# A change to a kernel

A Trainium2 kernel in raw Bass. Each change is traced through the code before it is run; then its result is given, and at the end why.

## The inputs

From the reference program:

~~~python
kernel_name = 'mk_conv_seq_d2_conv_nchw192_914bc8'
~~~

The reference program's inputs, by name, type and shape:

~~~text
x: float32 [8, 192, 64, 64]
L0_conv_ln_w: float32 [192]
L0_conv_ln_b: float32 [192]
L0_conv_in_proj_w: float32 [384, 192]
L0_conv_conv_w: float32 [192, 1, 3, 3]
L0_conv_conv_b: float32 [192]
L0_conv_x_proj_w: float32 [4, 20, 192]
L0_conv_dt_proj_w: float32 [4, 192, 12]
L0_conv_dt_proj_b: float32 [4, 192]
L0_conv_A_log: float32 [4, 192, 4]
L0_conv_Ds: float32 [4, 192]
L0_conv_out_norm_w: float32 [192]
L0_conv_out_norm_b: float32 [192]
L0_conv_out_proj_w: float32 [192, 192]
L1_conv_g_w: float32 [96, 192]
L1_conv_g_b: float32 [96]
L1_conv_theta_w: float32 [96, 192]
L1_conv_theta_b: float32 [96]
L1_conv_phi_w: float32 [96, 192]
L1_conv_phi_b: float32 [96]
L1_conv_W_w: float32 [192, 96]
L1_conv_W_b: float32 [192]
~~~

## The kernel

This version passes the check below. Parts that the changes do not touch are left out, as marked.

~~~python
from contextlib import ExitStack
import numpy as np
import concourse.bass as bass
from concourse import mybir
F32 = mybir.dt.float32
F32R = mybir.dt.float32r
ALU = mybir.AluOpType
ACT = mybir.ActivationFunctionType
AX = mybir.AxisListType
B, C, HH, WW = 8, 192, 64, 64
L = HH * WW
P = 128
R = C - P
NS, RANK, K = 4, 12, 4
O = 96
T = 512
NCH = L // T
RPC = T // WW
NX = RANK + 2 * NS
NT = NS + NS // 2
NP = NT // 2
LO = 32
PW = WW + 2
G = K * NCH
MT = L // P
MP = MT // 2
NU = 4 * NCH
ALOG_MAX = 85.0
V_LNW, V_LNB, V_CB, V_DS, V_ONW, V_ONB, V_WB = 0, 2, 4, 6, 14, 16, 18
V_A, V_TAP, V_TB, V_PB, NV = 20, 44, 62, 63, 64
def build(nc, nb, x, vec, w_in, w_x, w_dt, sel, fold, ident, w_out, w_att, gb, w_w, out):
# ... lines 32 to 34 left out
    with ctx:
        def sb(name, shape, dt=F32, where=ctx):
            return where.enter_context(nc.sbuf_tensor(name, shape, dt))
        def sem(name):
            return ctx.enter_context(nc.semaphore(name))
        pad0 = sb("pad0", [P, PW * PW])
        pad1 = sb("pad1", [P, PW * PW])
        gate = sb("gate", [P, 2, L])
# ... lines 43 to 70 left out
        ones = sb("ones", [P, P])
        padi = [pad0[:, :].rearrange("p (h w) -> p h w", w=PW), pad1[:, :].rearrange("p (h w) -> p h w", w=PW)]
        Y = [pad0, pad1]
        def chunk(t, c, order, lo=0, hi=P):
            if order == 0:
                return t[lo:hi, bass.ds(c * T, T)].rearrange("p (a b) -> p a b", b=WW)
            return t[lo:hi, 0:L].rearrange("p (h w) -> p w h", w=WW)[:, bass.ds(c * RPC, RPC), :]
        def flat(ap):
            return ap.rearrange("p (a b) -> p a b", b=WW)
# ... lines 80 to 89 left out
        db = sb("db", [R, T], where=lnx)
        sqa = sb("sqa", [P, T], where=lnx)
        sqb = sb("sqb", [R, T], where=lnx)
        lnv = sb("lnv", [P, T], where=lnx)
        rstd = sb("rstd", [P, T], where=lnx)
# ... lines 95 to 97 left out
        ob = sb("ob", [R, T], where=lnx)
        yt = sb("yt", [R, 2, T], where=lnx)
        phf = sb("phf", [O, T], where=lnx)
        zs = sb("zs", [P, 2, T], where=lnx)
# ... lines 102 to 127 left out
        ps = ctx.enter_context(nc.psum_tensor("ps", [P, 8, T], F32))
        rows = [nc.dram_tensor(f"rows{i}", [NS, T], F32, kind="Internal").ap() for i in range(2)]
# ... lines 130 to 133 left out
        def barrier(eng, b, n):
            eng.sem_inc(mark, 1)
            eng.drain().then_inc(stage_done, 1)
            eng.wait_ge(stage_done, b * (5 * stages) + (5 * (n + 1) + 5))
            eng.sem_inc(mark, 1)
        S = {n: sem(n) for n in (
            "consts_set", "dsum_set", "borders_set", "scan_set", "att_set", "thc_set", "mx_link",
            "x_loaded0", "x_loaded1", "x_free", "mean_ready", "dev_ready", "sq_ready", "var_ready", "rstd_ready",
            "scaled", "norm_ready", "z_ready", "xc_ready", "zs_ready", "gate_ready", "tap_ready",
            "conv_link", "conv_ready", "cs_ready", "u_ready",
            "xdbl_ready", "xd_ready", "xhi_ready", "xlo_ready", "dtpre_ready", "soft_ready", "res_ready", "sp_ready",
            "dt_ready", "du_ready", "dA_ready", "rows_saved", "b_loaded0", "b_loaded1", "cbc_ready", "dbu_ready", "scan_link",
            "hc_ready", "summed", "y0_added", "y1_added", "zero_h",
            "yt_ready", "mix_link", "gated_ready", "mixed", "x1_ready", "phi_ready", "phf_ready", "phh_ready", "phl_ready",
            "gt_ready", "gth_ready", "gtl_ready",
            "theta_ready", "thf_ready", "thh_ready", "thl_ready", "top_ready", "top_read", "nmx_ready", "shift_ready",
# ... lines 150 to 152 left out
        LOADS = [(vecs[:, :], vec), (win0[:, :], w_in[0:P]), (win1[:, :], w_in[P:C]), (wx0[:, :], w_x[0:P]), (wx1[:, :], w_x[P:2 * P]),
                 (wdt[:, :], w_dt), (foldw[:, :], fold), (eye[:, :], ident), (wo0[:, :], w_out[0:P]), (wo1[:, :], w_out[P:C]),
                 (wa0[:, :], w_att[0:P]), (wa1[:, :], w_att[P:C]), (gbr[:, :], gb), (ww[:, :], w_w), (gate[0:64, 0, 0:12 * P], sel)]
        NL = 16 * len(LOADS)
        def run_chunks(eng, b, body):
            def place(k, n):
                k, n = k + n // NCH, n % NCH
                return (k, n if k < 2 else NCH - 1 - n) if 0 <= k < K else None
            for k in range(K):
                for n in range(NCH):
                    body(k, n % 2, b * G + (k * NCH + n), place(k, n - 1), place(k, n), place(k, n + 1), place(k, n + 2))
        def run_project(eng, step):
            step(-1, 1, "n")
            step(0, 0, "np")
            step(1, 1, "np")
            step(2, 0, "npc")
            with eng.Fori(0, (NCH - 4) // 2) as cc:
                for e in range(2):
                    step(cc * 2 + (3 + e), (3 + e) % 2, "npcu")
            step(NCH - 1, 1, "pcu")
            step(NCH, 0, "cu")
            step(NCH + 1, 1, "cu")
            step(NCH + 2, 0, "u")
        def run_mix(eng, step):
            step(-1, 1, "n")
            step(0, 0, "np")
            with eng.Fori(0, (NCH - 4) // 2) as cc:
                for e in range(2):
                    step(cc * 2 + (1 + e), (1 + e) % 2, "np")
            step(NCH - 3, 1, "np")
            step(NCH - 2, 0, "np")
            step(NCH - 1, 1, "p")
        def run_attend(eng, attend):
            attend(0, 0, False, True)
            with eng.Fori(0, (NCH - 2) // 2) as cc:
                for e in range(2):
                    attend(cc * 2 + (1 + e), (1 + e) % 2, True, True)
            attend(NCH - 1, 1, True, False)
        TOPS = [0] + [2] * 7 + [3] * 6 + [0] * 2
        FIRST_TOP = [sum(TOPS[:m]) for m in range(MP)]
        assert sum(TOPS) == NU
        LAG = 2
        DEN_AT, RB_AT, WY_AT, WR_AT = 3, 4, 7, 9
        @block.sync
        def _(sp):
            for dst, src in LOADS:
                sp.dma_start(dst, src).then_inc(s_load, 16)
            sp.wait_ge(s_load, NL)
            barrier(sp, 0, -1)
            with sp.Fori(0, nb) as b:
                def loads(n):
                    with sp.Fori(0, NCH // 2) as cc:
                        for q in range(2):
                            i = (b * 2 + n) * NCH + cc * 2 + q
                            sp.wait_ge(S["x_free"], i + 1)
                            sl = bass.ds((cc * 2 + q) * T, T)
                            sp.dma_start(xa[:, q, :], xr[b, 0:P, sl]).then_inc(S[f"x_loaded{q}"], 16)
                            sp.dma_start(xb[:, q, :], xr[b, P:C, sl]).then_inc(S[f"x_loaded{q}"], 16)
                loads(0)
                barrier(sp, b, 0)
                def body(k, par, g, before, now, nxt, after):
                    sp.wait_ge(S["xd_ready"], g + 1)
                    sp.wait_ge(S["dbu_ready"], g * NP + 1)
                    sp.dma_start(rows[par], xd[RANK:RANK + NS, :]).then_inc(S["rows_saved"], 16)
                    sp.wait_ge(S["rows_saved"], g * 16 + 32)
                    whole = rows[par].rearrange("n t -> (n t)").unsqueeze(0).to_broadcast([P, NS * T])
                    sp.dma_start(bs[par][:, 0:2, :, :].rearrange("p q e t -> p (q e t)"), whole).then_inc(S[f"b_loaded{par}"], 16)
                    for half in range(2):
                        part = rows[par].rearrange("(e w) t -> w e t", w=2)[half:half + 1].to_broadcast([R, 2, T])
                        sp.dma_start(bs[par][half * R:half * R + R, 2, :, :], part).then_inc(S[f"b_loaded{par}"], 16)
                run_chunks(sp, b, body)
                barrier(sp, b, 1)
                loads(1)
                barrier(sp, b, 2)
                with sp.Fori(0, NCH) as c:
                    sp.wait_ge(S["fin_ready"], (b * NCH + c) * 2 + 4)
                    sl = bass.ds(c * T, T)
                    sp.dma_start(outr[b, 0:P, sl], fa[:, 0, :]).then_inc(S["out_stored"], 16)
                    sp.dma_start(outr[b, P:C, sl], fa[0:R, 1, :]).then_inc(S["out_stored"], 16)
                sp.wait_ge(S["out_stored"], b * (32 * NCH) + (32 * NCH + 32))
                barrier(sp, b, 3)
        @block.tensor
        def _(pe):
            mm = pe.matmul
            barrier(pe, 0, -1)
            def keep_clock(bank, n):
                for _ in range(n if bank else 0):
                    mm(ps[:, bank, :], selr[:, 0:P], selr[:, 0:T], start=True, stop=True)
            def mean_of(bank, a, r, s, spare):
                mm(ps[:, bank, :], avg[:, :], a, start=True, stop=False)
                keep_clock(spare, 1)
                mm(ps[:, bank, :], avg[0:R, :], r, start=False, stop=True).then_inc(S[s], 1)
                keep_clock(spare, 1)
            with pe.Fori(0, nb) as b:
                def two(bank, part):
                    w0 = slice(part * P, part * P + P)
                    mm(ps[:, bank, :], win0[:, w0], na[:, :], start=True, stop=False)
                    keep_clock(7, 1)
                    m = mm(ps[:, bank, :], win1[:, w0], nb_[:, :], start=False, stop=True)
                    return m
                def step(c, par, which):
                    i, j = b * NCH + c, b * NCH + (c + 1)
                    n = (b * 2) * NCH + (c + 1)
                    q = 1 - par
                    if "n" in which:
                        pe.wait_ge(S[f"x_loaded{q}"], (b * 2) * (16 * NCH) + (c + 1 - q) * 16 + 32)
                        mean_of(0, xa[:, q, :], xb[:, q, :], "mean_ready", 6)
                    if "p" in which:
                        pe.wait_ge(S["norm_ready"], i * 2 + 4)
                        pe.wait_ge(S["gate_ready"], i + 1)
                        two(4, 2)
                        keep_clock(6, 1)
                        two(5, 3).then_inc(S["z_ready"], 1)
                        keep_clock(6, 1)
                    if "n" in which:
                        pe.wait_ge(S["sq_ready"], n * 2 + 2)
                        mean_of(1, sqa[:, :], sqb[:, :], "var_ready", 6)
                    if "p" in which:
                        pe.wait_ge(S["tap_ready"], i * 2 + 2)
                        two(2, 0)
                        keep_clock(6, 1)
                        two(3, 1).then_inc(S["xc_ready"], 1)
                        keep_clock(6, 1)
                run_project(pe, step)
                barrier(pe, b, 0)
                def xdbl(k, c, g):
                    pe.wait_ge(S["xlo_ready"], g + 1)
                    order = k % 2
                    mm(flat(ps[0:64, 0, :]), wx0[:, k * 64:k * 64 + 64], chunk(u[:, 0], c, order), start=True, stop=False,
                       skip_group_check=True)
                    mm(flat(ps[0:64, 0, :]), wx1[:, k * 64:k * 64 + 64], chunk(u[:, 1], c, order), start=False,
                       stop=True, skip_group_check=True).then_inc(S["xdbl_ready"], 1)
                def dtproj(k, g):
                    pe.wait_ge(S["xd_ready"], g + 1)
                    pe.wait_ge(S["dt_ready"], g + 1)
                    for r in range(2):
                        m = mm(ps[:, 6 + r, :], wdt[:, (2 * k + r) * P:(2 * k + r + 1) * P], xd[:, :],
                               start=True, stop=True)
                    m.then_inc(S["dtpre_ready"], 1)
                def spread(q, par):
                    for e in range(2):
                        j = 2 * q + e
                        m = mm(ps[:, 4 + e, :], selr[:, j * P:(j + 1) * P], xhl[par][:, :], start=True, stop=True)
                    m.then_inc(S["cbc_ready"], 1)
                def sum_first(k, c, g):
                    pe.wait_ge(S["y0_added"], g + 1)
                    y = chunk((u[:, 0] if k == 0 else pad0), c, k % 2)
                    mm(flat(ps[:, 1, :]), (skip0 if k == 0 else eye)[:, :], y, start=True, stop=False)
                    pe.wait_ge(S["hc_ready"], g * NP + 4)
                    for e in range(2):
                        m = mm(ps[:, 1, :], eye[:, :], hc[:, 0, e, :], start=False, stop=False)
                    m.then_inc(S["summed"], 1)
                def sum_second(g):
                    pe.wait_ge(S["hc_ready"], g * NP + 5)
                    for e in range(2):
                        m = mm(ps[:, 1, :], eye[:, :], hc[:, 1, e, :], start=False, stop=(e == 1))
                    m.then_inc(S["summed"], 1)
                def sum_rest(k, c, g):
                    pe.wait_ge(S["y1_added"], g + 1)
                    pe.sem_inc(mark, 1)
                    y = chunk((u[:, 1] if k == 0 else pad1), c, k % 2, R, P)
                    mm(flat(ps[R:P, 0, :]), skip1[R:P, :] if k == 0 else eye[R:P, R:P], y, start=True, stop=False,
                       skip_group_check=True)
                    pe.wait_ge(S["hc_ready"], g * NP + 6)
                    for e in range(2):
                        m = mm(ps[R:P, 0, :], foldw[:, :], hc[:, 2, e, :], start=False, stop=(e == 1),
                               skip_group_check=True)
                    m.then_inc(S["summed"], 1)
                def body(k, par, g, before, now, nxt, after):
                    for q in range(NP):
                        s = g * NP + q
                        pe.wait_ge(S["hc_ready"], s + 3)
                        spread(q, par)
                        if q == 0 and after:
                            xdbl(*after, g + 2)
                        if q == 0 and before:
                            sum_second(g - 1)
                        if q == 1 and before:
                            sum_rest(*before, g - 1)
                        if q == 1 and after:
                            dtproj(after[0], g + 2)
                        if q == 2:
                            sum_first(*now, g)
                g_0 = b * G
                xdbl(0, 0, g_0)
                dtproj(0, g_0)
                xdbl(0, 1, g_0 + 1)
                dtproj(0, g_0 + 1)
                run_chunks(pe, b, body)
                sum_second(g_0 + G - 1)
                sum_rest(K - 1, 0, g_0 + G - 1)
                barrier(pe, b, 1)
                i_0 = b * NCH
                def theta_of(xa_, xb_):
                    mm(ps[0:O, 7, :], wa0[:, 0:O], xa_, start=True, stop=False)
                    mm(ps[0:O, 7, :], wa1[:, 0:O], xb_, start=False, stop=True).then_inc(S["theta_ready"], 1)
                def top(j, i, par, t, m, bank):
                    if j == 0:
                        pe.wait_ge(S["thh_ready"], i + 1)
                    pe.wait_ge(S["top_read"], i * NU + (j + 1))
                    mm(ps[:, bank, :], thc[par][0][0:O, t * P:(t + 1) * P], phh[0:O, bass.ds(m * T, T)],
                       start=True, stop=True).then_inc(S["top_ready"], 1)
                def early_top(c, t):
                    m = c - 1
                    if t == 0:
                        pe.wait_ge(S["phh_ready"], i_0 + c)
                        pe.wait_ge(S["thh_ready"], i_0 + 1)
                    pe.wait_ge(S["top_read"], i_0 * NU + m * 4 + (t + 1))
                    mm(ps[:, 6 + t % 2, :], thc[0][0][0:O, t * P:(t + 1) * P], phh[0:O, bass.ds(m * T, T)],
                       start=True, stop=True).then_inc(S["top_ready"], 1)
                def step(c, par, which):
                    i, j = b * NCH + c, b * NCH + (c + 1)
                    n = (b * 2 + 1) * NCH + (c + 1)
                    q = 1 - par
                    if "n" in which:
                        pe.wait_ge(S["yt_ready"], j + 1)
                        mean_of(0, pad0[:, bass.ds((c + 1) * T, T)], yt[:, q, :], "mean_ready", None)
                    if "p" in which:
                        pe.wait_ge(S["gated_ready"], i * 2 + 4)
                        for bank, lo, hi in ((2, 0, P), (3, P, C)):
                            mm(ps[0:hi - lo, bank, :], wo0[:, lo:hi], oa[:, :], start=True, stop=False)
                            m = mm(ps[0:hi - lo, bank, :], wo1[:, lo:hi], ob[:, :], start=False, stop=True)
                        m.then_inc(S["mixed"], 1)
                    if "n" in which:
                        pe.wait_ge(S["sq_ready"], n * 2 + 2)
                        mean_of(1, sqa[:, :], sqb[:, :], "var_ready", None)
                    early = "p" in which and not (isinstance(c, int) and c == 0)
                    if early:
                        early_top(c, 0)
                        early_top(c, 1)
                    if "p" in which:
                        pe.wait_ge(S["x1_ready"], i * 2 + 2)
                        pe.wait_ge(S["phl_ready"], i + 1)
                        mm(ps[0:O, 4, :], wa0[:, O:2 * O], na[:, :], start=True, stop=False)
                        mm(ps[0:O, 4, :], wa1[:, O:2 * O], nb_[:, :], start=False, stop=True)\
                            .then_inc(S["phi_ready"], 1)
                        if not early:
                            theta_of(na[:, :], nb_[:, :])
                        pe.wait_ge(S["gtl_ready"], i + 1)
                        for t in range(T // P):
                            dst = ps[:, 5, t * P:t * P + O]
                            mm(dst, na[:, t * P:(t + 1) * P], wa0[:, 2 * O:3 * O], start=True, stop=False)
                            mm(dst, nb_[:, t * P:(t + 1) * P], wa1[:, 2 * O:3 * O], start=False, stop=False)
                            m = mm(dst, ones[0:1, :], gbr[:, :], start=False, stop=True)
                        m.then_inc(S["gt_ready"], 1)
                    if early:
                        early_top(c, 2)
                        early_top(c, 3)
                run_mix(pe, step)
                barrier(pe, b, 2)
                def theta(c, i, before):
                    if before:
                        pe.wait_ge(S["fin_ready"], i * 2 - 2)
                    theta_of(pad0[:, bass.ds(c * T, T)], pad1[0:R, bass.ds(c * T, T)])
                def shift(i):
                    pe.wait_ge(S["nmx_ready"], i + 1)
                    for t in range(4):
                        q = mm(ps[O:O + 1, 7, t * P:(t + 1) * P], nmx[:, t:t + 1], eye[:, :], start=True, stop=True)
                    q.then_inc(S["shift_ready"], 1)
                def scores(mp, i, par):
                    s = i * MP + mp
                    if mp == 0:
                        pe.wait_ge(S["thc_ready"], i + 1)
                    pe.wait_ge(S["pf_ready"], s + 1)
                    for e in range(2):
                        m = 2 * mp + e
                        dst = ps[:, 2 * (mp % 2) + e, :]
                        kk = phh[:, m * P:(m + 1) * P]
                        mm(dst, kk, thc[par][0][:, :], start=True, stop=False)
                        mm(dst, phl[:, m * P:(m + 1) * P], thc[par][0][:, :], start=False, stop=False)
                        q = mm(dst, kk, thc[par][1][:, :], start=False, stop=True)
                    q.then_inc(S["st_ready"], 1)
                def weigh(mp, i):
                    s = i * MP + mp
                    pe.wait_ge(S["pl_ready"], s + 3)
                    if mp == 0:
                        pe.wait_ge(S["yraw_ready"], i + 1)
                    for e in range(2):
                        m = 2 * mp + e
                        dst = ps[0:O + 1, 4, :]
                        mm(dst, gth[:, m, :], ph[:, mp % 2, e, :], start=(m == 0), stop=False)
                        mm(dst, gtl[:, m, :], ph[:, mp % 2, e, :], start=False, stop=False)
                        q = mm(dst, gth[:, m, :], pl[:, mp % 2, e, :], start=False, stop=(m == MT - 1))
                    q.then_inc(S["pv_ready"], 1)
                def turn_den(i):
                    pe.wait_ge(S["yraw_ready"], i + 2)
                    for t in range(4):
                        q = mm(ps[:, 7, t:t + 1], yraw[O:O + 1, t * P:(t + 1) * P], ones[O:O + 1, 0:1],
                               start=True, stop=True)
                    q.then_inc(S["den_ready"], 1)
                def spread_den(i):
                    pe.wait_ge(S["rden_ready"], i + 1)
                    for t in range(4):
                        q = mm(ps[0:O, 7, t * P:(t + 1) * P], rbt[:, t, :], eye[:, :], start=True, stop=True)
                    q.then_inc(S["rb_ready"], 1)
                def output(i, part):
                    if part == 0:
                        pe.wait_ge(S["yn_ready"], i + 2)
                    else:
                        pe.wait_ge(S["fin_ready"], i * 2 + 3)
                    lo, hi = ((0, P), (P, C))[part]
                    mm(ps[0:hi - lo, 7, :], ww[:, lo:hi], yn[:, :], start=True, stop=True).then_inc(S["wy_ready"], 1)
                i_0 = b * NCH
                def attend(c, par, before, nxt):
                    i = i_0 + c
                    for mp in range(MP):
                        scores(mp, i, par)
                        if mp == 0 and nxt:
                            theta(c + 1, i + 1, before)
                        blocks = range(FIRST_TOP[mp], FIRST_TOP[mp] + TOPS[mp]) if nxt else ()
                        for j in blocks[:2]:
                            top(j, i + 1, 1 - par, j // (NU // 4), j % (NU // 4), 5 + j % 2)
                        if mp >= LAG:
                            weigh(mp - LAG, i)
                        elif before:
# ... lines 468 to 470 left out
                        if before:
# ... lines 472 to 479 left out
                            if mp == WR_AT:
                                output(i - 1, 1)
                        if nxt and mp == MP - 2:
                            if before:
                                pe.wait_ge(S["fin_ready"], i * 2 + 2)
# ... lines 485 to 498 left out
        def _(act):
            A = act.activation
# ... lines 501 to 506 left out
            with act.Fori(0, nb) as b:
                def squares(n):
                    act.wait_ge(S["dev_ready"], n * 2 + 2)
                    A(sqa[:, :], da[:, :], ACT.Square).then_inc(S["sq_ready"], 1)
                    A(sqb[:, :], db[:, :], ACT.Square).then_inc(S["sq_ready"], 1)
                def deviation(n):
                    act.wait_ge(S["var_ready"], n + 1)
                    A(lnv[:, :], ps[:, 1, :], ACT.Ln, bias=eps[:, :]).then_inc(S["rstd_ready"], 1)
                    act.wait_ge(S["rstd_ready"], n * 2 + 1)
                    A(rstd[:, :], lnv[:, :], ACT.Exp, scale=-0.5).then_inc(S["rstd_ready"], 1)
                def sigmoid(dst, src, name, at):
                    A(dst, src, ACT.Exp, scale=-1.0).then_inc(S[name], 1)
                    act.wait_ge(S[name], at + 1)
                    A(dst, dst, ACT.Ln, bias=1.0).then_inc(S[name], 1)
                    act.wait_ge(S[name], at + 2)
                    A(dst, dst, ACT.Exp, scale=-1.0).then_inc(S[name], 1)
                def step(c, par, which):
# ... lines 524 to 527 left out
                    if "u" in which:
                        w = b * NCH + (c - 3)
                        act.wait_ge(S["conv_ready"], w * 2 + 2)
                        act.wait_ge(S["u_ready"], w + 1)
                        sigmoid(cs[:, :, :], u[:, :, bass.ds((c - 3) * T, T)], "cs_ready", w * 3)
                    if "p" in which:
                        act.wait_ge(S["z_ready"], i + 1)
# ... lines 535 to 538 left out
                    if "p" in which:
                        act.wait_ge(S["xc_ready"], i + 1)
                        for r in range(2):
                            A(padi[r][:, bass.ds(c * RPC + 1, RPC), 1:1 + WW], flat(ps[:, 2 + r, :]), ACT.Copy)
                        for r in range(2):
                            A(u[:, r, bass.ds(c * T, T)], ps[:, 2 + r, :], ACT.Identity,
                              bias=vecs[:, V_CB + r:V_CB + r + 1],
                              scale=vecs[:, V_TAP + 9 * r + 4:V_TAP + 9 * r + 5]).then_inc(S["tap_ready"], 1)
# ... lines 547 to 549 left out
                def copy_xd(g):
                    act.wait_ge(S["xdbl_ready"], g + 1)
                    act.wait_ge(S["dtpre_ready"], g + 1)
                    act.wait_ge(S["rows_saved"], g * 16 + 16)
                    A(xd[0:NX, :], ps[0:NX, 0, :], ACT.Copy).then_inc(S["xd_ready"], 1)
                def copy_high(par, g):
                    act.wait_ge(S["cbc_ready"], g * NP + 1)
                    A(xhl[par][:, :], ps[0:64, 0, :], ACT.Copy).then_inc(S["xhi_ready"], 1)
                def soft_exp(g):
                    act.wait_ge(S["dtpre_ready"], g + 2)
                    A(za[:, :, :], ps[:, 6:8, :], ACT.Abs).then_inc(S["soft_ready"], 1)
                    act.wait_ge(S["soft_ready"], g * 4 + 1)
                    A(za[:, :, :], za[:, :, :], ACT.Exp, scale=-1.0).then_inc(S["soft_ready"], 1)
                def soft_log(par, g):
                    act.wait_ge(S["soft_ready"], g * 4 + 2)
                    A(ze[:, :, :], za[:, :, :], ACT.Identity, bias=1.0).then_inc(S["soft_ready"], 1)
                    act.wait_ge(S["du_ready"], g * 2)
                    A(dt[par][:, :, :], za[:, :, :], ACT.Ln, bias=1.0).then_inc(S["soft_ready"], 1)
                def decay(k, q, s, par, g):
                    if q == 0:
                        act.wait_ge(S["dt_ready"], g + 2)
                    for e in range(2):
                        j = 2 * q + e
                        act.wait_ge(S["scan_link"], s * 2 + (e + 5))
                        A(ps[:, 2 + e, :], dt[par][:, 0 if j < NS else 1, :], ACT.Exp,
                          scale=negA[:, k * NT + j:k * NT + j + 1]).then_inc(S["dA_ready"], 1)
                def add_y0(k, c, g):
                    act.wait_ge(S["summed"], g * NP + 5)
                    A(chunk(pad0, c, k % 2), flat(ps[:, 1, :]), ACT.Copy).then_inc(S["y0_added"], 1)
                def add_y1(k, c, g):
                    act.wait_ge(S["summed"], g * NP + 6)
                    A(chunk(pad1, c, k % 2, R, P), flat(ps[R:P, 0, :]), ACT.Copy).then_inc(S["y1_added"], 1)
                def body(k, par, g, before, now, nxt, after):
                    for q in range(NP):
# ... lines 584 to 586 left out
                        elif nxt:
                            decay(nxt[0], 0, s + 1, 1 - par, g + 1)
                        if q == 0 and nxt:
                            copy_high(1 - par, g + 1)
                        if q == 0 and after:
                            copy_xd(g + 2)
                        if q == 1 and before:
                            add_y0(*before, g - 1)
                        if q == 1 and after:
                            soft_exp(g + 2)
                        if q == 2 and before:
                            add_y1(*before, g - 1)
                        if q == 2 and after:
                            soft_log(par, g + 2)
                g_0 = b * G
# ... lines 602 to 613 left out
                def split_theta(i, par):
                    act.wait_ge(S["theta_ready"], i + 1)
                    A(thf[:, :], ps[0:O, 7, :], ACT.Identity, bias=vecs[0:O, V_TB:V_TB + 1])\
                        .then_inc(S["thf_ready"], 1)
                    act.wait_ge(S["thf_ready"], i + 1)
                    A(thc[par][0][0:O, :], thf[:, :], ACT.Copy).then_inc(S["thh_ready"], 1)
                def copy_rem(c, q):
                    A(yt[:, q, :], pad1[R:P, bass.ds(c * T, T)], ACT.Copy).then_inc(S["yt_ready"], 1)
                def step(c, par, which):
                    i, j = b * NCH + c, b * NCH + (c + 1)
# ... lines 624 to 627 left out
                    if "p" in which:
                        act.wait_ge(S["x1_ready"], i * 2 + 2)
                        A(pad0[:, bass.ds(c * T, T)], na[:, :], ACT.Copy)
                        A(pad1[0:R, bass.ds(c * T, T)], nb_[:, :], ACT.Copy)
                        act.wait_ge(S["phi_ready"], i + 1)
                        A(phf[:, :], ps[0:O, 4, :], ACT.Identity, bias=vecs[0:O, V_PB:V_PB + 1])\
                            .then_inc(S["phf_ready"], 1)
                        act.wait_ge(S["phf_ready"], i + 1)
                        A(phh[0:O, bass.ds(c * T, T)], phf[:, :], ACT.Copy).then_inc(S["phh_ready"], 1)
                        if not isinstance(c, int) or c + 2 < NCH:
                            copy_rem(c + 2, par)
                        act.wait_ge(S["gt_ready"], i + 1)
                        A(gth[:, bass.ds(c * 4, 4), 0:O], ps[:, 5, :].rearrange("p (t n) -> p t n", n=P)[:, :, 0:O],
                          ACT.Copy).then_inc(S["gth_ready"], 1)
                        act.wait_ge(S["phl_ready"], i + 2)
                        if isinstance(c, int) and c == 0:
                            split_theta(i, 0)
                copy_rem(0, 0)
# ... lines 646 to 648 left out
                def take_shift(i, par):
                    act.wait_ge(S["thl_ready"], i + 1)
                    act.wait_ge(S["shift_ready"], i + 1)
                    A(thc[par][0][O:O + 1, :], ps[O:O + 1, 7, :], ACT.Copy).then_inc(S["thc_ready"], 1)
                def read_sum(i):
                    act.wait_ge(S["pv_ready"], i * MP + (MP + 2))
                    act.wait_ge(S["yn_ready"], i + 1)
                    A(yraw[:, :], ps[0:O + 1, 4, :], ACT.Copy).then_inc(S["yraw_ready"], 1)
                i_0 = b * NCH
                def attend(c, par, before, nxt):
                    i = i_0 + c
                    for mp in range(MP):
                        s = i * MP + mp
                        if mp == MP - 1 and nxt:
                            take_shift(i + 1, 1 - par)
                        act.wait_ge(S["st_ready"], s + 1)
                        act.wait_ge(S["pl_ready"], s + 1)
                        A(pf[:, mp % 2, :, :], ps[:, 2 * (mp % 2):2 * (mp % 2) + 2, :], ACT.Exp)\
                            .then_inc(S["pf_ready"], 1)
                        if mp == 0 and nxt:
                            split_theta(i + 1, 1 - par)
                        if mp == LAG and before:
                            read_sum(i - 1)
                        act.wait_ge(S["pf_ready"], s + 3)
# ... lines 673 to 680 left out
        def _(pool):
# ... lines 682 to 686 left out
            with pool.Fori(0, nb) as b:
# ... lines 688 to 691 left out
                def step(c, par, which):
                    j = b * NCH + (c + 1)
                    if "u" in which:
                        w = b * NCH + (c - 3)
                        pool.wait_ge(S["cs_ready"], w * 3 + 3)
                        sl = bass.ds((c - 3) * T, T)
                        pool.tensor_tensor(u[:, :, sl], u[:, :, sl], cs[:, :, :], ALU.mult).then_inc(S["u_ready"], 1)
                    if "n" in which:
# ... lines 700 to 710 left out
                def residue(par, g):
                    pool.wait_ge(S["res_ready"], g + 1)
                    pool.wait_ge(S["soft_ready"], g * 4 + 4)
                    pool.tensor_tensor(dt[par][:, :, :], dt[par][:, :, :], ze[:, :, :], ALU.subtract).then_inc(S["sp_ready"], 1)
                def times_u(k, c, par, g):
                    pool.wait_ge(S["dt_ready"], g + 2)
                    pool.wait_ge(S["dbu_ready"], g * NP + 4)
                    for r in range(2):
                        m = pool.tensor_tensor(flat(du[:, r, :]), flat(dt[par][:, r, :]), chunk(u[:, r], c, k % 2), ALU.mult)
                        m.then_inc(S["du_ready"], 1)
                    pool.wait_ge(S["du_ready"], g * 2 + 4)
                def drive(q, s, par, g):
                    if q == 0:
                        pool.wait_ge(S[f"b_loaded{par}"], (g - par) * 24 + 48)
                    pool.wait_ge(S["scan_link"], s * 2 + 2)
                    r = 0 if 2 * q < NS else 1
                    pool.tensor_tensor(dbu[:, q, :, :], bs[par][:, q, :, :],
                                       du[:, r:r + 1, :].to_broadcast([P, 2, T]), ALU.mult).then_inc(S["dbu_ready"], 1)
                def body(k, par, g, before, now, nxt, after):
                    for q in range(NP):
                        s = g * NP + q
                        if q == 0:
                            drive(2, s + 2, par, g)
                        elif nxt:
                            drive(q - 1, s + 2, 1 - par, g + 1)
                        if q == 0 and nxt:
                            times_u(*nxt, 1 - par, g + 1)
                        if q == 2 and after:
                            residue(par, g + 2)
                g_0 = b * G
# ... lines 741 to 755 left out
        def _(dve):
            TT, TS, STT = dve.tensor_tensor, dve.tensor_scalar, dve.scalar_tensor_tensor
            dve.wait_ge(s_load, NL)
            TS(negA[:, :], vecs[:, V_A:V_A + K * NT], ALOG_MAX, None, ALU.min).then_inc(S["consts_set"], 1)
            for r in range(2):
                dve.tensor_reduce(dsum[:, r:r + 1], vecs[:, V_DS + 4 * r:V_DS + 4 * r + 4], AX.X, ALU.add)\
                    .then_inc(S["dsum_set"], 1)
            dve.wait_ge(S["dsum_set"], 2)
            TS(skip0[:, :], eye[:, :], dsum[:, 0:1], None, ALU.mult)
            TS(skip1[R:P, :], eye[R:P, R:P], dsum[R:P, 1:2], None, ALU.mult)
            dve.wait_ge(S["consts_set"], 2)
            TS(negA[:, :], negA[:, :], -1.0, None, ALU.mult)
            for name, n in (("x_free", 2), ("fin_ready", 2), ("gated_ready", 2), ("norm_ready", 2), ("gate_ready", 1), ("tap_ready", 2), ("u_ready", 1),
                            ("xlo_ready", 1), ("dt_ready", 1), ("hc_ready", 3), ("cbc_ready", 4), ("summed", 3), ("y0_added", 1),
# ... lines 770 to 774 left out
            def link(ins, name, n):
                ins.then_inc(S[name], 1)
                dve.wait_ge(S[name], n)
            with dve.Fori(0, nb) as b:
                def deviate(n, srca, srcb):
                    dve.wait_ge(S["mean_ready"], n + 1)
                    TT(da[:, :], srca, ps[:, 0, :], ALU.subtract).then_inc(S["dev_ready"], 1)
                    TT(db[:, :], srcb, ps[0:R, 0, :], ALU.subtract).then_inc(S["dev_ready"], 1)
                FIRST_TAPS = 7
                def convolve(c, part):
                    w = b * NCH + c
                    for n in (range(FIRST_TAPS), range(FIRST_TAPS, 8))[part]:
                        t = n if n < 4 else n + 1
                        dy, dx = t // 3, t % 3
                        for r in range(2):
                            acc = chunk(u[:, r], c, 0)
                            src = padi[r][:, bass.ds(c * RPC + dy, RPC), dx:dx + WW]
                            if n > 0:
                                dve.wait_ge(S["conv_link"], w * 14 + (2 * n - 1 + r))
                            STT(acc, src, vecs[:, V_TAP + 9 * r + t:V_TAP + 9 * r + t + 1], acc, ALU.mult, ALU.add)\
                                .then_inc(S["conv_link" if n < 7 else "conv_ready"], 1)
                def step(c, par, which):
                    i, j = b * NCH + c, b * NCH + (c + 1)
# ... lines 798 to 804 left out
                    if "c" in which:
                        dve.wait_ge(S["borders_set"], b * 8 + 8)
                        if isinstance(c, int) and c > NCH:
                            dve.wait_ge(S["tap_ready"], (b * NCH + (c - 2)) * 2 + 4)
                        else:
                            dve.wait_ge(S["tap_ready"], (b * NCH + (c - 1)) * 2 + 4)
                        convolve(c - 2, 0)
# ... lines 812 to 815 left out
                    if "p" in which:
                        dve.wait_ge(S["zs_ready"], i * 3 + 3)
                        TT(gate[:, :, bass.ds(c * T, T)], ps[:, 4:6, :], zs[:, :, :], ALU.mult)\
                            .then_inc(S["gate_ready"], 1)
                    if "c" in which:
# ... lines 821 to 827 left out
                def low_half(par, g):
                    dve.wait_ge(S["xhi_ready"], g + 1)
                    TT(xhl[par][LO:LO + 32, :], ps[LO:LO + 32, 0, :], xhl[par][LO:LO + 32, :].bitcast(F32),
                       ALU.subtract).then_inc(S["xlo_ready"], 1)
                def residue(g):
                    dve.wait_ge(S["soft_ready"], g * 4 + 3)
                    STT(ze[:, :, :], ze[:, :, :], -1.0, za[:, :, :], ALU.add, ALU.subtract).then_inc(S["res_ready"], 1)
                def softplus(par, g):
                    dve.wait_ge(S["sp_ready"], g + 1)
                    STT(dt[par][:, :, :], ps[:, 6:8, :], 0.0, dt[par][:, :, :], ALU.max, ALU.add).then_inc(S["dt_ready"], 1)
                def scans(k, q, s):
                    step = -1 if k >= 2 else 1
                    end = T - 1 if step == 1 else 0
                    dve.wait_ge(S["dbu_ready"], s + 5)
                    for e in range(2):
                        j = 2 * q + e
                        dve.wait_ge(S["dA_ready"], s * 2 + (e + 1))
                        dve.tensor_tensor_scan(h[:, j, ::step], ps[:, 2 + e, ::step], dbu[:, q, e, ::step],
                                               h[:, j, end:end + 1], ALU.mult, ALU.add)\
                            .then_inc(S["scan_link"], 1)
                def times_c(q, s):
                    dve.wait_ge(S["scan_link"], s * 2 + 8)
                    dve.wait_ge(S["cbc_ready"], s + 5)
                    dve.wait_ge(S["summed"], s + 1)
                    TT(hc[:, q, :, :], h[:, 2 * q:2 * q + 2, :], ps[:, 4:6, :], ALU.mult).then_inc(S["hc_ready"], 1)
                def body(k, par, g, before, now, nxt, after):
                    for q in range(NP):
                        s = g * NP + q
                        scans(k, q, s)
                        if q == 0 and nxt:
                            low_half(1 - par, g + 1)
                        times_c(q, s)
                        if q == 0 and nxt:
                            softplus(1 - par, g + 1)
                        if q == 2 and after:
                            residue(g + 2)
                    if nxt and nxt[0] != k:
                        end = T - 1 if nxt[0] < 2 else 0
                        dve.wait_ge(S["hc_ready"], g * NP + (NP + 3))
                        dve.sem_inc(mark, 1)
# ... lines 868 to 879 left out
                def low_theta(i, par):
                    dve.wait_ge(S["thh_ready"], i + 1)
                    TT(thc[par][1][0:O, :], thf[:, :], thc[par][0][0:O, :].bitcast(F32), ALU.subtract)\
                        .then_inc(S["thl_ready"], 1)
                def early_top(m, t, col, bank):
                    dve.wait_ge(S["top_ready"], i_0 * NU + m * 4 + (t + 1))
                    dve.tensor_reduce(mx[:, t, col:col + 1], ps[:, bank, :], AX.X, ALU.max).then_inc(S["top_read"], 1)
                def step(c, par, which):
                    i, j = b * NCH + c, b * NCH + (c + 1)
                    n = (b * 2 + 1) * NCH + (c + 1)
                    if "n" in which:
                        dve.wait_ge(S["gated_ready"], j * 2 + 2)
                        deviate(n, pad0[:, bass.ds((c + 1) * T, T)], yt[:, 1 - par, :])
                    if "p" in which:
                        dve.wait_ge(S["mixed"], i + 1)
# ... lines 895 to 899 left out
                        dve.sem_inc(S["x_free"], 1)
                        early = not (isinstance(c, int) and c == 0)
                        if early:
                            early_top(c - 1, 0, 1 + par, 6)
                            early_top(c - 1, 1, 1 + par, 7)
                    if "n" in which:
# ... lines 906 to 911 left out
                        link(TS(db[:, :], db[:, :], vecs[0:R, V_ONW + 1:V_ONW + 2], vecs[0:R, V_ONB + 1:V_ONB + 2],
                                ALU.mult, ALU.add), "mix_link", at + 4)
                        sl = bass.ds((c + 1) * T, T)
                        TT(oa[:, :], da[:, :], gate[:, 0, sl], ALU.mult).then_inc(S["gated_ready"], 1)
                        TT(ob[:, :], db[:, :], gate[0:R, 1, sl], ALU.mult).then_inc(S["gated_ready"], 1)
                    if "p" in which:
                        sl = bass.ds(c * T, T)
                        dve.wait_ge(S["phh_ready"], i + 1)
                        TT(phl[0:O, sl], phf[:, :], phh[0:O, sl].bitcast(F32), ALU.subtract)\
                            .then_inc(S["phl_ready"], 1)
                        dve.wait_ge(S["gth_ready"], i + 1)
                        gs = bass.ds(c * 4, 4)
                        TT(gtl[:, gs, 0:O], ps[:, 5, :].rearrange("p (t n) -> p t n", n=P)[:, :, 0:O],
                           gth[:, gs, 0:O].bitcast(F32), ALU.subtract).then_inc(S["gtl_ready"], 1)
                        if early:
# ... lines 927 to 930 left out
                            TT(mx[:, :, 0:1], mx[:, :, 0:1], mx[:, :, 1 + par:2 + par], ALU.max)\
                                .then_inc(S["mx_link"], 1)
                        else:
                            low_theta(i, 0)
                run_mix(dve, step)
                barrier(dve, b, 2)
                def top(j, i):
                    dve.wait_ge(S["top_ready"], i * NU + (j + 1))
                    t, m = j // (NU // 4), j % (NU // 4)
                    dve.tensor_reduce(mx[:, t, m:m + 1], ps[:, 5 + j % 2, :], AX.X, ALU.max)\
                        .then_inc(S["top_read"], 1)
                def negate(i, first=False):
                    dve.wait_ge(S["top_read"], i * NU + NU + 2)
                    if first:
                        dve.wait_ge(S["mx_link"], i + NCH)
                        dve.tensor_reduce(nmx[:, :], mx[:, :, 0:4], AX.X, ALU.max, negate=True)\
                            .then_inc(S["nmx_ready"], 1)
                    else:
                        dve.wait_ge(S["shift_ready"], i)
                        dve.tensor_reduce(nmx[:, :], mx[:, :, :], AX.X, ALU.max, negate=True)\
                            .then_inc(S["nmx_ready"], 1)
                def low_exp(mp, s):
                    dve.wait_ge(S["ph_ready"], s + 1)
                    TT(pl[:, mp % 2, :, :], pf[:, mp % 2, :, :], ph[:, mp % 2, :, :].bitcast(F32), ALU.subtract)\
                        .then_inc(S["pl_ready"], 1)
                def invert(i):
                    dve.wait_ge(S["den_ready"], i + 1)
                    dve.reciprocal(rcol[:, :], ps[:, 7, 0:4]).then_inc(S["inv_link"], 1)
                    dve.wait_ge(S["inv_link"], i + 1)
                    for t in range(4):
                        m = TS(rbt[:, t, :], ones[:, 0:O], rcol[:, t:t + 1], None, ALU.mult)
                    m.then_inc(S["rden_ready"], 1)
                def divide(i):
                    dve.wait_ge(S["rb_ready"], i + 1)
                    TT(yn[:, :], yraw[0:O, :], ps[0:O, 7, :], ALU.mult).then_inc(S["yn_ready"], 1)
                def finish(c, i, part):
                    dve.wait_ge(S["wy_ready"], i * 2 + (part + 1))
                    if part == 0:
                        dve.wait_ge(S["out_stored"], i * 32 + 32)
                    hi = (P, R)[part]
                    STT(fa[0:hi, part, :], ps[0:hi, 7, :], vecs[0:hi, V_WB + part:V_WB + part + 1],
                        (pad0, pad1)[part][0:hi, bass.ds(c * T, T)], ALU.add, ALU.add).then_inc(S["fin_ready"], 1)
                i_0 = b * NCH
                def attend(c, par, before, nxt):
                    i = i_0 + c
                    for mp in range(MP):
                        if mp == 1 and nxt:
                            low_theta(i + 1, 1 - par)
                        if nxt:
                            for j in range(FIRST_TOP[mp], FIRST_TOP[mp] + TOPS[mp]):
                                top(j, i + 1)
                            if mp > 0 and FIRST_TOP[mp] == NU and FIRST_TOP[mp - 1] < NU:
                                negate(i + 1)
                        low_exp(mp, i * MP + mp)
# ... lines 985 to 1005 left out
def kernel(x, L0_conv_ln_w, L0_conv_ln_b, L0_conv_in_proj_w, L0_conv_conv_w, L0_conv_conv_b, L0_conv_x_proj_w,
           L0_conv_dt_proj_w, L0_conv_dt_proj_b, L0_conv_A_log, L0_conv_Ds, L0_conv_out_norm_w, L0_conv_out_norm_b,
           L0_conv_out_proj_w, L1_conv_g_w, L1_conv_g_b, L1_conv_theta_w, L1_conv_theta_b, L1_conv_phi_w,
           L1_conv_phi_b, L1_conv_W_w, L1_conv_W_b, _nb=B, _run=None):
    f = lambda a: np.ascontiguousarray(np.asarray(a))
    rem2 = lambda a: np.concatenate([a[..., P:C], a[..., P:C]], -1)
    vec = np.zeros((P, NV), np.float32)
    def put(col, v, twice=False):
        v = f(v)
        vec[:, col] = v[:P]
        vec[:, col + 1] = rem2(v)
    for col, v in ((V_LNW, L0_conv_ln_w), (V_LNB, L0_conv_ln_b), (V_CB, L0_conv_conv_b), (V_ONW, L0_conv_out_norm_w),
                   (V_ONB, L0_conv_out_norm_b), (V_WB, L1_conv_W_b)):
        put(col, v)
    ds, al, cw = f(L0_conv_Ds), f(L0_conv_A_log), f(L0_conv_conv_w).reshape(C, 9)
    for k in range(K):
        vec[:, V_DS + k], vec[:, V_DS + 4 + k] = ds[k, :P], rem2(ds[k])
        for n in range(NS):
            vec[:, V_A + k * NT + n] = al[k, :P, n]
# ... lines 1025 to 1034 left out
    for k in range(K):
        w_x[:C, 64 * k:64 * k + NX] = w_x[:C, 64 * k + LO:64 * k + LO + NX] = xp[k].T
        both = np.concatenate([dp[k].T, np.zeros((2 * NS, C), np.float32), db[k][None]], 0)
        w_dt[:, 2 * k * P:(2 * k + 1) * P], w_dt[:, (2 * k + 1) * P:(2 * k + 2) * P] = both[:, :P], rem2(both)
    sel = np.zeros((64, 2 * NT, P), np.float32)
    for w in range(2):
        for j in range(NT):
            for p in range(P):
                n = j if j < NS else 2 * (j - NS) + p // R
                sel[RANK + w * NS + n, w * NT + j, p] = sel[LO + RANK + w * NS + n, w * NT + j, p] = 1.0
    arrays = {
# ... lines 1046 to 1048 left out
        "w_att": np.concatenate([f(L1_conv_theta_w).T, f(L1_conv_phi_w).T, f(L1_conv_g_w).T], 1),
        "gb": f(L1_conv_g_b)[None], "w_w": f(L1_conv_W_w).T,
    }
    arrays = {f"in_{n}": np.ascontiguousarray(a) for n, a in arrays.items()}
# ... lines 1053 to 1055 left out
    aps = [nc.dram_tensor(n, a.shape, F32, kind="ExternalInput").ap() for n, a in arrays.items()]
    res = nc.dram_tensor("out", [_nb, C, HH, WW], F32, kind="ExternalOutput").ap()
# ... lines 1058 to 1062 left out
~~~

## The check

Each version is built for the chip and then run in the instruction-level simulator with its race detector on. The run must end, and the outputs must be finite and agree with the reference within bounds. A version can fail by a data race, a semaphore race, a deadlock, NaN or inf, wrong values, a read of memory that it has not written, or a refusal by the build. The simulator fills memory that was never written with NaN and refuses most reads of bytes that still belong to an earlier tile.

## Change 1, to the kernel above

~~~diff
--- before.py
+++ after.py
@@ -236,7 +236,7 @@
             mm = pe.matmul
             barrier(pe, 0, -1)
             def keep_clock(bank, n):
-                for _ in range(n if bank else 0):
+                for _ in range(n):
                     mm(ps[:, bank, :], selr[:, 0:P], selr[:, 0:T], start=True, stop=True)
             def mean_of(bank, a, r, s, spare):
                 mm(ps[:, bank, :], avg[:, :], a, start=True, stop=False)
@@ -366,16 +366,20 @@
                     q = 1 - par
                     if "n" in which:
                         pe.wait_ge(S["yt_ready"], j + 1)
-                        mean_of(0, pad0[:, bass.ds((c + 1) * T, T)], yt[:, q, :], "mean_ready", None)
+                        if not (isinstance(c, int) and c < 1):
+                            pe.wait_ge(S["phf_ready"], i)
+                        mean_of(0, pad0[:, bass.ds((c + 1) * T, T)], yt[:, q, :], "mean_ready", 4)
                     if "p" in which:
                         pe.wait_ge(S["gated_ready"], i * 2 + 4)
                         for bank, lo, hi in ((2, 0, P), (3, P, C)):
                             mm(ps[0:hi - lo, bank, :], wo0[:, lo:hi], oa[:, :], start=True, stop=False)
+                            keep_clock(4, 1)
                             m = mm(ps[0:hi - lo, bank, :], wo1[:, lo:hi], ob[:, :], start=False, stop=True)
                         m.then_inc(S["mixed"], 1)
+                        keep_clock(4, 1)
                     if "n" in which:
                         pe.wait_ge(S["sq_ready"], n * 2 + 2)
-                        mean_of(1, sqa[:, :], sqb[:, :], "var_ready", None)
+                        mean_of(1, sqa[:, :], sqb[:, :], "var_ready", 4)
                     early = "p" in which and not (isinstance(c, int) and c == 0)
                     if early:
                         early_top(c, 0)
@@ -394,6 +398,8 @@
                             mm(dst, na[:, t * P:(t + 1) * P], wa0[:, 2 * O:3 * O], start=True, stop=False)
                             mm(dst, nb_[:, t * P:(t + 1) * P], wa1[:, 2 * O:3 * O], start=False, stop=False)
                             m = mm(dst, ones[0:1, :], gbr[:, :], start=False, stop=True)
+                            if "n" in which:
+                                keep_clock(0, 1)
                         m.then_inc(S["gt_ready"], 1)
                     if early:
                         early_top(c, 2)
~~~

### Trace

1. The diff, hunk by hunk.
 - `keep_clock` drops its `if bank` test, so bank 0 and any given bank now emit filler matmuls.
 - In the PE mix `step`, "n" gains `pe.wait_ge(S["phf_ready"], i)` except for integer c < 1, and the first `mean_of` gets spare bank 4 in place of `None`.
 - "p" gains `keep_clock(4, 1)` between the two matmuls of banks 2 and 3, and once more after `mixed`.
 - The second `mean_of` also gets spare bank 4.
 - In the gt loop, `keep_clock(0, 1)` follows each t when "n" is in `which`.

2. Does the new guard leave a caller passing `None`? The printed calls pass 7, 6, 4 or 0, and both former `None` arguments are now 4. The filler writes [128, 512] fp32, exactly one 2 KiB bank, from `selr`, the operand already used by the projection fillers. It is legal for TensorE.

3. Does a filler inside an open accumulation disturb that group? Banks 0, 1, 2 and 3 are filled while the filler targets bank 4. The Trainium skill's PSUM page limits the clearing done by a first matmul to the bank it writes, so the open sums survive. In gt, `keep_clock(0, 1)` comes after the `stop=True` matmul of each t and is in bank 0, not 5. `m` still names the gt matmul, so `gt_ready` is attached to the right instruction.

4. Can bank 0 be overwritten while DVE reads the mean? `deviate` reads `ps[:, 0, :]` twice and raises `dev_ready`. `squares` waits for `n * 2 + 2` and raises `sq_ready` twice. PE waits `sq_ready >= n * 2 + 2` before `mean_of(1, ...)`, hence before gt. Both DVE reads are finished, and the `"n" in which` test keeps the filler to steps that contain that wait. Bank 0 closes.

5. Bank 4 in mix: PE writes phi there, `mm(ps[0:O, 4, :], ...)`, and ACT reads it with `A(phf[:, :], ps[0:O, 4, :], ...)`, raising `phf_ready`. ACT's own wait `i + 1` after chunk i shows one increment per chunk from zero.
 - c = -1: no phi is outstanding in this batch, and `barrier(pe, b, 1)` precedes.
 - c = 0: still no earlier phi in this batch, so no wait is needed.
 - c = 1, b = 0: the wait is for 1, so phi of chunk 0 has been read.
 - c = 5: the wait is for 5, so chunk 4 has been read.
 - c = NCH-2 = 6: the wait is for 6, so chunk 5 has been read.

 The "p" fillers of those steps follow the same wait.

6. Can that wait deadlock? At step c it needs phf of chunk c-1, whose `phi_ready` PE issued in step c-1. Before that read, ACT's printed waits concern step c-1 only. Lines 624 to 627 are left out, but nothing printed makes chunk c-1 depend on PE's step c. No cycle appears.

7. The last trip is `step(NCH - 1, 1, "p")`, c = 7, with no "n". The `phf_ready` wait is therefore absent, yet "p" still issues `keep_clock(4, 1)` three times. Does another wait cover ACT's read of phi for chunk 6? The first wait is `gated_ready >= 7*2+4 = 18`. With the initial 2, that is the gating of chunk 7.

8. DVE raises that gating inside its step 6, at `TT(ob[:, :], ...)`, which precedes its `wait_ge(S["phh_ready"], i + 1)` for chunk 6. So the gating does not itself follow phf of chunk 6. It depends on the chunk 7 statistics. The PE variance matmul for them is issued before phi of chunk 6, and the printed ACT phf follows the left-out block. Nothing printed lets `gated_ready` imply the read.

9. Do PE's waits after phi in step 6 cover it? `gtl_ready >= 7`, with an initial 1 (without which PE would wait on its own result), means gtl of chunk 5. `early_top(6, 2)` and `early_top(6, 3)` need `top_read` at 5*4+3 and 5*4+4. Allowing for the initial 2 (`negate` waits NU + 2), these are the reads of tops 0 and 1, which DVE makes before its `phh_ready` wait. None implies phf of chunk 6.

10. In step 7, `early_top(c, 0)` does wait `phh_ready >= 7`, which would cover the read, but it comes after all three fillers. So PE may write bank 4 while ACT is still to read, or is reading, phi of chunk 6. The timing may leave slack, because gt and two tops lie between, but no semaphore orders the pair. The PSUM page also makes a TensorE write beside a ScalarE read of one bank and quadrant a collision.

11. Weighing: the guards on bank 0 and on steps -1 to 6 hold, and no hang or build refusal was found. The unordered write and read of bank 4 at the final "p" step is present in every batch. The forecast is a data race in PSUM bank 4, between the filler matmul of step NCH-1 and ACT's phf read of chunk NCH-2.

Verdict before the run: it fails with a data race (chance of passing: 9 in 100).

### Result

The version failed with a data race.

~~~text
PsumBankConflict: PSUM bank conflict (core 0): PE WRITE(ps) and the earlier Activation READ(ps) both use PSUM bank 4, partitions 0-31, and nothing orders them: the earlier instruction is Activation instruction #637 and engine PE is only synchronized with Activation instructions through #634.
Prior Instruction I-7656 : ACT Activation wait:S[phi_ready]>=R[Activation_tmp_4926] out=[dt.float32@phf_set:[[512, 96], [1, 512]]] in=[dt.float32@ps_set+2048:[[4096, 96], [1, 512]], dt.float32@vecs_set+63:[[64, 96], [1, 1]], 1, 0] func=ActivationFunctionType.Identity  update:S[phf_ready]++1
Current Instruction I-2866 :  PE Matmult out=[dt.float32@ps_set+2048:[[4096, 128], [1, 512]]] in=[dt.float32r@selr_set:[[768, 64], [1, 512]], dt.float32r@selr_set:[[768, 64], [1, 128]]] start_tensor_calc=True stop_tensor_calc=True tile_size=(64, 128) tile_position=(0, 0) 
~~~

## Trying a fix

Steps 7 to 10 found this: the filler writing bank 4 is PE's I-2866, the unordered phi read Activation's #637 (I-7656). PE's ordering reaches only #634, likely the chunk 7 statistics. A repair by a wait must order every "p" filler after that read, so the wait belongs before them.

~~~diff
--- before.py
+++ after.py
@@ -372,4 +372,5 @@
                     if "p" in which:
                         pe.wait_ge(S["gated_ready"], i * 2 + 4)
+                        pe.wait_ge(S["phf_ready"], i)
                         for bank, lo, hi in ((2, 0, P), (3, P, C)):
                             mm(ps[0:hi - lo, bank, :], wo0[:, lo:hi], oa[:, :], start=True, stop=False)
~~~

At c = 7 the wait for i needs phf of chunk 6, whose phi PE issued in step 6, so no printed wait closes a cycle. The increment for chunk c follows PE's own phi of step c, hence follows the wait. At c = 0 the count is already met; in steps 1 to 6 the wait repeats the existing one. The bank 0 filler keeps its `sq_ready` guard. Left-out lines remain the main risk. Chance of passing: 92 in 100.

The patched version passed the check.

The run confirms that the added wait removes the reported conflict; it does not test the bank 0 filler alone, and the patched version was not run on a chip. It cures the fault and keeps every filler. In step 7 it gives up starting the first `wo0` matmul before ACT's read. By the printed lines, moving the existing wait with its test above `if "n" in which` would serve too; that form was not run. "Likely the chunk 7 statistics" guesses at left-out lines.

## Why change 1 failed

The deciding rule is the message's: two engines that use one PSUM bank and partitions must be ordered. The Trainium skill's PSUM page agrees, by bank and quadrant. Before the change mix had no filler; its next bank 4 write, phi, came after `phl_ready`, which follows the read.

A chip (not run) could suffer a collision if the filler met the read, or a lost phi if it came first; no wait forbids either.

The trace in hindsight. The forecast was right. Step 7 decided it, by running the last trip and finding "p" without the wait; steps 8 to 10, which hold, then showed that no other wait covers the read before the fillers. Recounted: `gated_ready` 18 less the initial 2 is 16, eight chunks of two; `top_read` 23 and 24 less 2 are 21 and 22, tops 0 and 1 of block 5; `gtl_ready` 7 less 1 is 6, chunks 0 to 5. Steps 6 and 8 rested partly on left-out ACT lines. The result settles the doubt of step 8. The patched version's run shows no failure from the bank 0 fillers of step 4 or the wait of step 6.

To carry over. When filler matmuls reuse a PSUM bank that another engine reads, check each variant of the step, the last trip above all, for a wait before the filler that orders it after the read, directly or through another engine; a wait under one flag does not guard fillers under another in a step that runs without the first.
